# A change to a kernel

A Trainium2 kernel in raw Bass. Each change is traced through the code before it is run; then its result is given, and at the end why.

## The inputs

The reference program's inputs, by name, type and shape:

~~~text
x: float32 [4, 256, 256]
ctx_1024: float32 [4, 256, 128]
fside_BxSx2_0: float32 [4, 256, 2]
g_xattn: float32 [2]
g_ffn: float32 [2]
L0_xattn_in_proj_w: float32 [256, 128]
L0_xattn_conv_w: float32 [256, 1, 4]
L0_xattn_conv_b: float32 [256]
L0_xattn_x_proj_w: float32 [40, 256]
L0_xattn_dt_proj_w: float32 [256, 8]
L0_xattn_dt_proj_b: float32 [256]
L0_xattn_A_log: float32 [256, 16]
L0_xattn_D: float32 [256]
L0_ffn_gate_w: float32 [8, 256]
L0_ffn_gate_proj: float32 [8, 176, 256]
L0_ffn_up_proj: float32 [8, 176, 256]
L0_ffn_down_proj: float32 [8, 256, 176]
L1_xattn_Wq: float32 [256, 256]
L1_xattn_Wkv: float32 [128, 512]
L1_xattn_Wout: float32 [256, 256]
L1_xattn_bout: float32 [256]
L1_ffn_W_gate: float32 [16, 256]
L1_ffn_W_qkv: float32 [768, 256]
~~~

## The kernel

This version passes the check below. Parts that the changes do not touch are left out, as marked.

~~~python
from contextlib import ExitStack
import concourse.bass as bass
from concourse import mybir
F32 = mybir.dt.float32
BF16 = mybir.dt.bfloat16
I32 = mybir.dt.int32
ALU = mybir.AluOpType
ACT = mybir.ActivationFunctionType
AX = mybir.AxisListType
P = 128
B, L, C = 4, 256, 256
T = B * L // P
# ... lines 13 to 34 left out
LAG = 2
# ... lines 36 to 39 left out
def flamingo_program(nc, d, out):
    ctx = ExitStack()
    with ctx:
# ... lines 43 to 45 left out
        def S(name):
            if name not in sems:
                sems[name] = ctx.enter_context(nc.semaphore(name))
            return sems[name]
# ... lines 50 to 141 left out
        esp = second[:, 0, :].rearrange("p (b f) -> p b f", b=2)
        ssp = second[:, 1, :].rearrange("p (b f) -> p b f", b=2)
        fsp = second[:, 2, :].rearrange("p (b f) -> p b f", b=2).bitcast(I32)
        yT = xnT
        gate_up_w = at(WEIGHTS, [4 * NF, P])
        downT = at(DOWN, [NF, C])
        hid = at(HID, [NF, 512])
        sg = at(0, [2, L]); ab = at(2 * L, [L])
        PAIR = 2 * 16 * 256 // 2
        slot_at = [BCAT, PAIR, WEIGHTS, 0]
        assert BCAT + PAIR <= WEIGHTS
        Pb = [at(WEIGHTS + PAIR + 1024 * n, [4 * 256]) for n in range(4)]
        assert WEIGHTS + PAIR + 4096 <= HID
        qs = [at(n, [16, 256], BF16) for n in slot_at]
        ks = [at(n + 2048, [16, 256], BF16) for n in slot_at]
        qs2 = [at(n, [H2, 256], BF16) for n in slot_at]
        qx2 = [at(n + 2048, [H2, 256], BF16, rows=19) for n in slot_at]
        ks2 = sb("ks2", [P, NT], BF16)
        kx2 = sb("kx2", [19, NT], BF16)
        twT = kx2[0:8, :].bitcast(F32)
        def tw_tile(q, f):
            if f < 5:
                return at(3 * L + L * f, [L])
            if q:
                return at(2048 + L * (f - 5), [L])
            return wq1[:, f - 5, :] if f < 7 else tw_rest(f - 7)
        def tw_rest(n):
            return wq2[:, n, :] if n < 2 else ks2[:, :].bitcast(F32)[:, L * (n - 2):L * (n - 1)]
        mx = sb("mx", [P, 2, 2, 16])
        mb = sb("mb", [P, 2, 16], BF16)
        mr = sb("mr", [P, 2, 16])
        tmpq_of = [k2T[:, :, 0:512], xn[:, 4:8, :].rearrange("p (k a) c -> p k (a c)", k=2)]
        m3 = sb("m3", [P, 2, 2, 48])
        mrow = sb("mrow", [48, 2, 256], BF16)
        rec = sb("rec", [P, T, 16])
        kt = [xn[:, 4 * h:4 * h + 4, :].rearrange("p t c -> p (t c)")[:, 0:4 * 147]
              .rearrange("p (t r) -> p t r", t=4) for h in range(2)]
        kb = sb("kb", [P, T, D2], BF16)
        qr, osb, attn = k1T, k2T, xn
        kd = nc.dram_tensor("kd", (H1, 3, 3, D1, NT), BF16, kind="Internal").ap()
        qd = nc.dram_tensor("qd", (H1, 3, D1, NT), BF16, kind="Internal").ap()
        q2d = nc.dram_tensor("q2d", (H2, 3, D2, NT), BF16, kind="Internal").ap()
        bcd = nc.dram_tensor("bcd", (B, 2, NS, L), F32, kind="Internal").ap()
        twd = nc.dram_tensor("twd", (B, E, L), F32, kind="Internal").ap()
        gl = sb("gl", [P, T, H2])
        gi = sb("gi", [P, T, H2]); gm = sb("gm", [P, T]); gt = sb("gt", [P, T, H2]); gs = sb("gs", [P, T])
        kvp = cosT[:, :].rearrange("p (a b) -> p a b", a=2)
        ksv = sb("ksv", [P, T, 2, D2])
        fin = sinT[:, 0:2 * C].rearrange("p (a b) -> p a b", a=2)
        psum = ctx.enter_context(nc.psum_tensor("psum", [P, 8, 512], F32))
        def bank(i, n=1):
            return psum[:, i:i + n, :].rearrange("p a b -> p (a b)")
        def state(i):
            return bank(2 * (i % 2), 2)
        block = ctx.enter_context(nc.Block())
        xt = d["x"].rearrange("b (t p) c -> p (b t) c", p=P)
        ot = out.rearrange("b (t p) c -> p (b t) c", p=P)
        def batch_of(u):
            return 2 * (u // 4) + u % 2
        def half_of(u):
            return u // 2 % 2
        def m_loaded(u):
            return 48 * (u // RING + 1)
# ... lines 205 to 211 stand in the diff
                maxima_at[s, i0 + c] = range(n, n + counts[c])
# ... lines 213 to 219 stand in the diff
                return 4 * prob_of[s - 1] + 3 if s - 1 in prob_of else None
            return 4 * prob_of[s] + i // 2 - 1 if i % 2 == 0 and s in prob_of else None
# ... lines 222 to 228 stand in the diff
            return 6 + (NF * q + NF - 1) % 2
        def tw_group(f):
            return f // 4
        tw_groups = [[f for f in range(NF) if f // 4 == n] for n in range(3)]
        def experts_of(f):
            cut = (f * P // FD + 1) * FD - f * P
            return [(f * P // FD, 0, min(cut, P))] + ([(f * P // FD + 1, cut, P)] if cut < P else [])
        def tw_loads(n):
            return 16 * sum(len(experts_of(f)) for f in tw_groups[n])
        @block.sync
        def _(sp):
            def load(dst, name, s):
                sp.dma_start(dst, d[name]).then_inc(S(s), 16)
            load(win, "win", "ld_w")
            for half in range(2):
                sp.dma_start(ctxT[:, HT * half:HT * half + HT], d["ctxT"][:, HT * half:HT * half + HT])\
                  .then_inc(S(f"ld_ctx{half}"), 16)
                if half == 0:
                    sp.dma_start(x[:, :, :], xt).then_inc(S("ld_x"), 16)
            load(xproj, "xproj", "ld_small")
            load(dtw, "dtw", "ld_small")
            load(dtb[:, :], "dtb", "ld_small")
            for dst, name in ((pos, "pos"), (ident[:, :], "ident"), (ecs, "ecs"), (wk1, "wk1"), (wk2, "wk2"), (wv, "wv")):
                load(dst, name, "ld_kv")
            for n, name in enumerate(("gateT", "upT")):
                for k in range(2):
                    sp.dma_start(gate_up_w.rearrange("p (f n k) c -> p f n k c", n=2, k=2)[:, :, n, k, :],
                                 d[name][:, k, :].rearrange("p (f c) -> p f c", f=NF)).then_inc(S("ld_moe"), 16)
            def store_bc(half):
                sp.wait_ge(S("xd_copied"), half + 1)
                sp.dma_start(bcd[2 * half:2 * half + 2].rearrange("b a n t -> (a n) b t"),
                             xd[0:2 * NS, half, :].rearrange("p (b t) -> p b t", b=2)).then_inc(S("bc_stored"), 16)
            def load_b(i):
                q, n = i // PAIRS, 2 * (i % PAIRS)
                if i % (2 * PAIRS) == 0:
                    sp.wait_ge(S("bc_stored"), 16 * (q // 2 + 1))
                if i >= BCR:
                    sp.wait_ge(S("dBu_ready"), i - BCR + 1)
                sp.dma_start(Bs[i % BCR], bcd[q][0, n:n + 2, :].unsqueeze(0).to_broadcast([P, 2, L]))\
                  .then_inc(S(f"b_slot{i % BCR}"), 16)
            def load_c(i):
                q, n = i // PAIRS, 2 * (i % PAIRS)
                if i >= BCR:
                    sp.wait_ge(S("prod_ready"), i - BCR + 1)
                sp.dma_start(Cs[i % BCR], bcd[q][1, n:n + 2, :].unsqueeze(0).to_broadcast([P, 2, L]))\
                  .then_inc(S(f"c_slot{i % BCR}"), 16)
            def store_tw(q):
                sp.wait_ge(S("twT_ready"), q + 1)
                sp.dma_start(twd[q], twT[:, L * (q % 2):L * (q % 2) + L]).then_inc(S("tw_stored"), 16)
                sp.wait_ge(S("tw_stored"), 16 * (q + 1))
            def load_tw(q, n):
                if q:
                    sp.wait_ge(S("hid_ready"), NF * q)
                for f in tw_groups[n]:
                    for e, p0, p1 in experts_of(f):
                        sp.dma_start(tw_tile(q, f)[p0:p1, :], twd[q][e].unsqueeze(0).to_broadcast([p1 - p0, L]))\
                          .then_inc(S(f"tw_group{n}"), 16)
            def store_k(c):
                sp.wait_ge(S("k_parts"), (2, 4, 6)[c])
                for a in range(3):
                    for k in range(2):
                        sp.dma_start(kd[16 * k:16 * k + 16, c, a, :, :], parts[:, c, k, :])\
# ... lines 291 to 344 left out
            def load_m(u):
                sp.wait_ge(S("m_copied"), u + 1)
# ... lines 347 to 372 left out
            for u in range(LAG, UNITS):
                if u + LAG < UNITS:
                    sp.wait_ge(S("lt"), 8 * (u - LAG + 1))
                    sp.wait_ge(S("logit"), 16 * (u - LAG + 1))
                    load_k(u + LAG)
                    if u == LAG:
                        load_m(u)
                        store_q(1, 0)
                    load_q(u + LAG)
                    if u == LAG:
                        store_q(1, 1)
                if u > LAG:
# ... lines 385 to 397 left out
            def load_m2(b):
                sp.wait_ge(S("m_copied"), UNITS + b + 1)
# ... lines 400 to 414 left out
        def _(pe):
# ... lines 416 to 488 left out
            for i in range(PAIRS):
# ... lines 490 to 495 left out
                for j in ctx_jobs_of.get(i, ()):
# ... lines 497 to 568 left out
            def maxima1(u, i, jj):
                qt, g = i // 4, i % 4
                for j in range(2):
                    h = 4 * g + 2 * jj + j
                    m = pe.matmul(psum[:, jj, 256 * j:256 * j + 256],
                                  qs[u % RING][0:ROWS1, h, P * qt:P * qt + P],
                                  ks[u % RING][0:ROWS1, h, :], start=True, stop=True)
                return m
            def turn_m(u, at):
                pe.wait_ge(S("m_parts"), u + 1)
                for qt in range(2):
                    m = pe.transpose(psum[0:48, at, P * qt:P * qt + P], m3[:, u % 2, qt, :], ident[:, :])
# ... lines 581 to 586 left out
            def early_maxima(n):
                if n == 0:
                    pe.wait_ge(S("q_out"), 4)
                maxima(n)
            pe.wait_ge(S("ld_moe"), 64)
            pe.wait_ge(S("ld_down"), 16)
            for q in range(3):
                router(q)
                for f in range(NF):
                    if f == TURN_W:
                        turn_weights(q)
                    gate_up(q, f)
                    if q == 2 and f in (5, 7):
                        pe.wait_ge(S("twT_ready"), 3)
                        if f == 7:
                            pe.wait_ge(S("n2_out"), 1)
                        turn_half(0, (f - 5) // 2, 4)
                    if q == 2 and f == 9:
                        pe.wait_ge(S("n2_out"), 2)
                        pe.wait_ge(S("ld_late"), 16 * 11)
                        q_half(0, 0, 0, 4)
                    if f < 2:
                        if f or q == 0:
                            add_state(PAIRS * (q + 1) + f)
                    if f - 2 in unit_after:
                        add_state(PAIRS * (q + 1) + unit_after[f - 2])
                if q < 2:
                    pe.wait_ge(S("twT_ready"), q + 1)
                    add_input(q + 2)
                else:
                    pe.wait_ge(S("q_out"), 1)
                    q_half(0, 1, 0, 4)
                for t in range(2):
                    down(q, t)
                if q < 2:
                    add_state(PAIRS * (q + 2))
            pe.wait_ge(S("prod_ready"), SCANS)
            router(3)
            for f in range(NF):
                if f == TURN_W:
                    turn_weights(3)
                gate_up(3, f)
                if f < 2:
                    q_half(0, f, 1, 2 + f)
                if f >= MAX0:
                    for n in range(2 * (f - MAX0), 2 * (f - MAX0) + 2):
                        early_maxima(n)
            for t in range(2):
                down(3, t)
            pe.wait_ge(S("ld_heads"), 32)
            def weighed_values(G):
                u = G // 4
                pe.wait_ge(S("prob"), 2 * G + 2)
                if G:
                    pe.wait_ge(S("o_copied"), G)
                for kt in range(2):
                    q0 = P * kt if u >= UNITS else 0
                    for j in range(4):
                        v = values1(G, kt, j) if u < UNITS else va2[:, 2 * (u - UNITS) + kt, :]
                        m = pe.matmul(psum[32 * j:32 * j + 32, 6, q0:256], v,
                                      Pb[2 * (G % 2) + kt][:, (256 - q0) * j:(256 - q0) * (j + 1)],
                                      start=(kt == 0), stop=(kt == 1), skip_group_check=True,
                                      tile_position=(0, 32 * j))
# ... lines 650 to 656 stand in the diff
                    m = pe.transpose(psum[:, 7, P * g:P * g + P], osb[:, u % 2, 256 * g + P * qt:256 * g + P * qt + P],
                                     ident[:, :])
                m.then_inc(S("o_turned"), 1)
            def turn_maxima(s, u):
                if s == LAG:
                    pe.wait_ge(S("x2"), 4)
# ... lines 663 to 669 stand in the diff
                    pe.wait_ge(S("x3"), 2)
                if s == 11:
                    pe.wait_ge(S("a_out1"), 2)
                turn_m(u, 7)
            def project(half, c, at):
                for t in range(4 * half + 2 * c, 4 * half + 2 * c + 2):
                    dst = psum[:, at, C * (t % 2):C * (t % 2) + C]
                    for k in range(2):
                        pe.matmul(dst, xnT[:, k, P * t:P * t + P], wout[:, k, :], start=(k == 0), stop=False)
                    m = pe.matmul(dst, onesr[:, :], bout[:, :], start=False, stop=True)
                m.then_inc(S("proj1"), 1)
            def gate_logits(half, at):
                for t in range(4 * half, 4 * half + 4):
                    for k in range(2):
                        m = pe.matmul(psum[:, at, H2 * (t % 4):H2 * (t % 4) + H2], xnT[:, k, P * t:P * t + P],
                                      wg16[:, k, :], start=(k == 0), stop=(k == 1))
                m.then_inc(S("gate_logit"), 1)
            def q2_half(half, k, at):
                for kk in range(2):
                    m = pe.matmul(bank(at), wqkv[:, kk, P * k:P * k + P], xnT[:, kk, 512 * half:512 * half + 512],
                                  start=(kk == 0), stop=(kk == 1))
                m.then_inc(S("q2_proj"), 1)
            def keys_values(t, at):
                for kk in range(2):
                    m = pe.matmul(bank(at), xnT[:, kk, P * t:P * t + P], wqkv[:, kk, C:3 * C],
                                  start=(kk == 0), stop=(kk == 1))
                m.then_inc(S("kv_proj"), 1)
            def turn_keys(half, at):
                pe.wait_ge(S("kt_ready"), half + 1)
                for t in range(4):
                    pe.transpose(psum[:, at, P * t:P * t + P], kt[half][:, t, 0:P], ident[:, :])
                    m = pe.transpose(psum[0:19, at + 1, P * t:P * t + P], kt[half][:, t, P:P + 19], ident[:, :])
# ... lines 702 to 711 stand in the diff
                    pe.wait_ge(S("o_norm"), 10)
                    pe.wait_ge(S("a_out0"), 2)
                    project(0, 0, 7)
# ... lines 715 to 721 stand in the diff
                        project(1, c, c)
                if p == 2:
                    pe.wait_ge(S("max"), 16 * (UNITS + 2 * half))
                    pe.wait_ge(S("x3"), 2 * half + 2)
                    for k in range(2):
                        turn_half(half, k, k, "xn3", "n3_turned")
                if p == 3:
                    pe.wait_ge(S(f"n3_out{half}"), 2)
                    gate_logits(half, 1)
                    q2_half(half, 0, 0)
                if p == 4:
                    pe.wait_ge(S("gl_read"), half + 1)
                    q2_half(half, 1, 1)
                if p == 5:
                    for n in range(2):
                        pe.wait_ge(S("q2_read"), 2 * half + n + 1)
                        keys_values(4 * half + n, n)
                if p == 6:
# ... lines 740 to 746 stand in the diff
                if 0 <= job < 6:
                    if job == 0:
                        pe.wait_ge(S("m_copied"), 2)
                    if job == 1:
                        pe.wait_ge(S("n2_out"), 3)
                    if job == 2:
                        pe.wait_ge(S("n2_out"), 4)
                    if job > 2:
                        pe.wait_ge(S("q_out"), 4 + job - 2)
                    if job < 2:
                        turn_half(1, job, 7)
                    else:
                        q_half(1, job % 2, (job - 2) // 2, 7)
            def probs1(u, g, kt, at):
                for j in range(4):
                    m = pe.matmul(psum[:, at + j // 2, 256 * (j % 2):256 * (j % 2) + 256],
                                  ks[u % RING][0:ROWS1 + 3, 4 * g + j, P * kt:P * kt + P],
                                  qs[u % RING][0:ROWS1 + 3, 4 * g + j, :], start=True, stop=True)
                return m
            def values1(G, kt, j):
                h = (2 * batch_of(G // 4) + kt) * H1 + 16 * half_of(G // 4) + 4 * (G % 4) + j
                return vflat[:, V1 * h:V1 * h + 32]
            def ready2(b):
                pe.wait_ge(S("ks_out"), 2 * (b // 2) + 2)
                pe.wait_ge(S(f"q_slot{b}"), 48 * (UNITS // RING) + 64)
            def maxima2(b, i, jj):
                qt, g = i // 4, i % 4
                n = P * (qt + 1)
                o = psum[:, jj, 0:2 * n]
                for j in range(2):
                    h = 4 * g + 2 * jj + j
                    pe.matmul(o[:, n * j:n * j + n], qs2[b][:, h, P * qt:P * qt + P],
                              ks2[:, L * b:L * b + n], start=(j == 0), stop=False, skip_group_check=True)
                m = pe.matmul(o.rearrange("p (j k) -> p j k", j=2)[:, :, n - P:n], identb[:, :], maskA[:, :, P:2 * P],
                              start=False, stop=True, skip_group_check=True)
                return m
            def probs2(b, g, kt, at):
                q0 = P * kt
                n = 256 - q0
                for jj in range(2):
                    h = 4 * g + 2 * jj
                    o = psum[:, at + jj, 0:2 * n]
                    pe.matmul(o, ks2[:, L * b + q0:L * b + q0 + P], qs2[b][:, h:h + 2, q0:256],
                              start=True, stop=False, skip_group_check=True)
                    pe.matmul(o, kx2[:, L * b + q0:L * b + q0 + P], qx2[b][:, h:h + 2, q0:256],
                              start=False, stop=False, skip_group_check=True)
                    m = pe.matmul(o.rearrange("p (j k) -> p j k", j=2)[:, :, 0:P], identb[:, :], maskB[:, :, 0:P],
                                  start=False, stop=True, skip_group_check=True)
                return m
            for s in STEPS:
# ... lines 797 to 803 stand in the diff
                    if now is not None:
                        n = 8 * now + i
                        if i == 0:
                            pe.wait_ge(S(f"m_slot{now % RING}"), m_loaded(now))
                        if n >= 2:
                            pe.wait_ge(S("prob"), n - 1)
                        if now < UNITS:
                            m = probs1(now, i // 2, i % 2, 2 + 2 * (i % 2))
# ... lines 812 to 818 stand in the diff
                    if i in (2, 4) and s - 1 in prob_of:
                        turn_values(s, prob_of[s - 1], i // 2 - 1)
                    side(s, i)
        def rotate_step(eng, step, half, k, n):
            hs = slice(512 * half, 512 * half + 512)
            q, p2, count = qr[:, k, hs], tmpq_of[half][:, k, :], 3 * half
            def done(ins, c):
                ins.then_inc(S(f"q_parts{k}"), 1)
                eng.wait_ge(S(f"q_parts{k}"), count + c + 1)
            if n == 0:
                eng.wait_ge(S("k_stored"), 288)
                eng.wait_ge(S("q_out"), 4 * half + 2 * k + 2)
                step(eng.tensor_tensor(q, q, cosT[:, hs], ALU.mult))
            if n == 1:
                step(eng.tensor_tensor(p2, p2, sinT[:, hs], ALU.mult))
            if n == 2:
                step(eng.tensor_tensor(q, q, p2, ALU.add))
            if n == 3:
                done(eng.tensor_copy(parts[:, 0, k, hs], q), 0)
            if n == 4:
                step(eng.tensor_tensor(q, q, parts[:, 0, k, hs], ALU.subtract))
            if n == 5:
                done(eng.tensor_copy(parts[:, 1, k, hs], q), 1)
            if n == 6:
                eng.tensor_tensor(parts[:, 2, k, hs], q, parts[:, 1, k, hs], ALU.subtract)\
                    .then_inc(S(f"q_parts{k}"), 1)
        def rotate(eng, step, half, k):
            for n in range(7):
                rotate_step(eng, step, half, k, n)
        @block.scalar
        def _(act):
            chain = [0]
            def link(ins):
                chain[0] += 1
                ins.then_inc(S("act_chain"), 1)
                act.wait_ge(S("act_chain"), chain[0])
            def rstd_half(half, n=2):
                hs = slice(4 * half, 4 * half + 4)
                act.wait_ge(S(f"mv{n}"), half + 1)
                link(act.activation(lnv[:, hs], mv[:, hs, 1], ACT.Ln, bias=consts[:, 0:1]))
                act.activation(rstd[:, hs], lnv[:, hs], ACT.Exp, scale=-0.5).then_inc(S(f"rstd{n}"), 1)
            def turned_out(half, k, at):
                act.wait_ge(S("n2_turned"), 2 * half + k + 1)
                act.activation(xnT[:, k, 512 * half:512 * half + 512], bank(at), ACT.Copy).then_inc(S("n2_out"), 1)
            def q_out(half, n, k, at):
                act.wait_ge(S("q_proj"), 4 * half + 2 * k + n + 1)
                if half == n == k == 0:
                    act.wait_ge(S("k_parts"), 6)
                dst = tmpq_of[half][:, k, :] if n else qr[:, k, 512 * half:512 * half + 512]
                act.activation(dst, bank(at), ACT.Copy).then_inc(S("q_out"), 1)
            def m_out(u, at):
                act.wait_ge(S("m_turned"), u + 1)
                if u >= 2:
                    act.wait_ge(S(f"m_slot{(u - 2) % RING}"), m_loaded(u - 2))
                act.activation(mrow[:, u % 2, :], psum[0:48, at, 0:256], ACT.Copy).then_inc(S("m_copied"), 1)
            def load(dst, name, s):
                act.dma_start(dst, d[name]).then_inc(S(s), 16)
            load(convw, "convw", "ld_conv")
            load(convb[:, :], "convb", "ld_small")
            act.preload_act_table_set(SILU_TANH)
            for dst, name in ((consts[:, :], "consts"), (negA[:, :, :], "alog"), (Dp[:, :], "dp"),
                              (gates[:, :], "gates")):
                load(dst, name, "ld_small")
# ... lines 882 to 978 left out
            for i in range(PAIRS - 1):
# ... lines 980 to 991 left out
                for j in ctx_jobs_of.get(i + 1, ()):
# ... lines 993 to 1063 left out
                        second_weight(q)
                    if f in unit_after and PAIRS * (q + 1) + unit_after[f] + 1 < SCANS:
                        i = PAIRS * (q + 1) + unit_after[f] + 1
                        decay(i)
                        if i == PAIRS + 3:
                            series_add(3)
                        if i in (21, 22, 24):
                            key_cast((21, 22, 24).index(i))
                    if q == 2 and f == 3:
                        act.wait_ge(S("shift_ready"), 2)
                        for t in range(4):
                            act.activation(xn[:, t, :], x[:, t, :], ACT.Identity, bias=shift[:, t:t + 1],
                                           scale=rstd[:, t:t + 1]).then_inc(S("xn2"), 1)
                    if q == 2 and f in (6, 8):
                        turned_out(0, (f - 6) // 2, 4)
                    if q == 2 and f == 10:
                        q_out(0, 0, 0, 4)
                if q < 2:
                    decay(PAIRS * (q + 2) + 1)
                if q == 0:
                    act.preload_act_table_set(SILU_TANH)
                    gate_y(1)
                if q == 1:
                    key_cast(3)
                if q == 2:
                    q_out(0, 1, 0, 4)
                act.preload_act_table_set(LN_EXP)
                rstd_first(q + 1)
                normalise(q + 1)
                n1_out(q + 1)
                if q < 2:
                    decay(PAIRS * (q + 2) + 2)
                if q == 1:
                    rstd_half(0)
            act.preload_act_table_set(SILU_TANH)
            for f in range(NF):
                if f == TURN_W:
                    weights_out(3)
                step(3, f)
                if f == 0:
                    second_weight(3)
                if f < 2:
                    q_out(0, f, 1, 2 + f)
            act.preload_act_table_set(LN_EXP)
            m_out(0, 5)
            rstd_half(1)
            def gate_exp(half):
                act.wait_ge(S("gdiff"), half + 1)
                hs = slice(4 * half, 4 * half + 4)
                act.activation(gt[:, hs, :], gt[:, hs, :], ACT.Exp).then_inc(S("gexp"), 1)
            def keys_out(half, at):
                act.wait_ge(S("ks_turned"), half + 1)
                hs = slice(512 * half, 512 * half + 512)
                act.activation(ks2[:, hs], bank(at), ACT.Copy).then_inc(S("ks_out"), 1)
                act.activation(kx2[:, hs], psum[0:19, at + 1, :], ACT.Copy).then_inc(S("ks_out"), 1)
            def half_out(half, k, at, turned, done):
                act.wait_ge(S(turned), 2 * half + k + 1)
                act.activation(xnT[:, k, 512 * half:512 * half + 512], bank(at), ACT.Copy).then_inc(S(done), 1)
            def q2_high(half, k, at):
                if k == 0:
                    act.wait_ge(S("q_stored"), 96 * (half + 1))
                act.wait_ge(S("q2_proj"), 2 * half + k + 1)
                act.activation(parts[:, 0, k, 512 * half:512 * half + 512], bank(at), ACT.Copy)\
# ... lines 1127 to 1134 stand in the diff
                    for k in range(2):
                        half_out(half, k, k, "n3_turned", f"n3_out{half}")
                if p in (3, 4):
# ... lines 1138 to 1144 stand in the diff
                    turned_out(1, job, 7)
                if 2 <= job < 6:
                    q_out(1, job % 2, (job - 2) // 2, 7)
            for s in STEPS:
                now = prob_of.get(s)
                for i in range(8):
                    if (s, i) in turn_at:
                        m_out(turn_at[s, i], 7)
                    if now is not None:
                        n, g, kt = 8 * now + i, 4 * now + i // 2, i % 2
                        act.wait_ge(S("lt"), n + 1)
                        if g >= 2:
                            act.wait_ge(S("o_sum"), g - 1)
                        wide = 512 - 256 * kt if now >= UNITS else 512
                        act.activation(Pb[2 * (g % 2) + kt][:, 0:2 * wide].rearrange("p (a b) -> p a b", a=2),
                                       psum[:, 2 + 2 * kt:4 + 2 * kt, 0:wide], ACT.Exp,
                                       scale=float(D1 if now < UNITS else D2) ** -0.5).then_inc(S("prob"), 1)
                    G = value_at(s, i)
                    if G is not None:
                        act.wait_ge(S("o_sum"), G + 1)
                        if G >= 8 and G % 4 == 0:
                            act.wait_ge(S("o_turned"), 2 * (G // 4 - 1))
                        act.activation(osb[:, G // 4 % 2, 256 * (G % 4):256 * (G % 4) + 256], psum[:, 6, 0:256],
                                       ACT.Copy).then_inc(S("o_copied"), 1)
                    side(s, i)
        @block.gpsimd
        def _(pool):
            chain = [0]
            def link(ins):
                chain[0] += 1
                ins.then_inc(S("pool_chain"), 1)
                pool.wait_ge(S("pool_chain"), chain[0])
            pool.memset(small_c[:, :], SMALL)
            pool.memset(vflat[:, :], 1.0).then_inc(S("vaug_ones"), 1)
            pool.wait_ge(S("ld_kv"), 16 * 6)
            a4 = ang.rearrange("p t (s a i) -> p t s a i", s=2, a=2)
            for s in range(2):
                for i in range(2):
                    last = pool.tensor_scalar(a4[:, :, s, :, i], pos, 10000.0 ** (-i / 2), 0.0, ALU.mult, ALU.add)
            link(last)
            for s in range(2):
                c8 = slice(4 * s, 4 * s + 4)
                last = pool.tensor_scalar(rnd[:, :, c8], ang[:, :, c8], 1.0 / 6.283185307179586,
                                          0.25 if s == 0 else 0.0, ALU.mult, ALU.add)
            link(last)
            link(pool.tensor_scalar(rnd, rnd, 1.0, ROUND, ALU.mult, ALU.add))
            link(pool.tensor_scalar(rnd, rnd, ROUND, 1.0, ALU.subtract, ALU.mult))
            for part in (TWO_PI_HI, TWO_PI_LO):
                link(pool.tensor_scalar(trig, rnd, -part, 0.0, ALU.mult, ALU.add))
                link(pool.tensor_tensor(ang, ang, trig, ALU.add))
            link(pool.tensor_scalar(ang[:, :, 0:4], ang[:, :, 0:4], 1.0, 1.5707963267948966, ALU.mult, ALU.add))
            pool.tensor_scalar(ang, ang, PI_IN, -PI_IN, ALU.min, ALU.max).then_inc(S("ang_ready"), 1)
            dst = cv[1][:, 0, :].rearrange("p (b l) -> p b l", b=2)
            for j in range(KCONV - 2, -1, -1):
                o = KCONV - 1 - j
                pool.wait_ge(S("tap_done"), 4 + KCONV - 1 - j)
                m = pool.tensor_tensor(dst[:, :, o:L], dst[:, :, o:L],
                                       taps[j].rearrange("p (b l) -> p b l", b=2)[:, :, 0:L - o], ALU.add)
                if j:
                    link(m)
            m.then_inc(S("conv_added"), 1)
            def feed(i):
                if i % (2 * PAIRS) == 0:
# ... lines 1208 to 1224 left out
            def rope_keys(i):
                n = {12: 0, 14: 1, 17: 2, 18: 3, 19: 4, 20: 5, 23: 7, 24: 8, 26: 10, 27: 11}.get(i, -1)
# ... lines 1227 to 1254 left out
            for i in range(1, SCANS):
# ... lines 1256 to 1260 left out
                if q >= 0:
                    for f in weighed.get(p, ()):
# ... lines 1263 to 1307 left out
        def _(v):
# ... lines 1309 to 1416 left out
            def maxima(n):
                u, i, jj = n // 16, n % 16 // 2, n % 2
                qt, g = i // 4, i % 4
                w = P * (qt + 1) if u >= UNITS else 256
# ... lines 1421 to 1424 left out
                v.tensor_reduce(mx[:, u % 2, qt, h:h + 2], psum[:, jj, 0:2 * w].rearrange("p (j k) -> p j k", j=2),
# ... lines 1426 to 1515 left out
                if f >= MAX0:
                    for n in range(2 * (f - MAX0), 2 * (f - MAX0) + 2):
                        maxima(n)
            for n in range(16, 32):
                maxima(n)
            second_residual(3)
            half_stats(1, 2, 6)
            def finish1(u, qt):
                t, k = 2 * batch_of(u) + qt, half_of(u)
                v.wait_ge(S("o_turned"), 2 * u + qt + 1)
                o = bank(7).rearrange("p (h e) -> p h e", e=32)
                link(v.reciprocal(rec[:, t, :], o[:, :, D1]))
                v.tensor_tensor(attn[:, t, P * k:P * k + P].rearrange("p (h e) -> p h e", e=D1), o[:, :, 0:D1],
                                rec[:, t, :].unsqueeze(2).to_broadcast([P, 16, D1]), ALU.mult)\
                 .then_inc(S("o_norm"), 1)
            def best_head(half, at):
                hs = slice(4 * half, 4 * half + 4)
                v.wait_ge(S("gate_logit"), half + 1)
                v.tensor_copy(gl[:, hs, :], psum[:, at, 0:4 * H2].rearrange("p (t e) -> p t e", t=4))\
                 .then_inc(S("gl_read"), 1)
                v.wait_ge(S("gl_read"), half + 1)
                first_best(gl[:, hs, :], gm[:, hs], gi[:, hs, :], gt[:, hs, :], gs[:, hs], rank16[:, :], H2, 4)
                v.tensor_tensor(gt[:, hs, :], gl[:, hs, :], bc_of(gm[:, hs], H2, 4), ALU.subtract)\
                 .then_inc(S("gdiff"), 1)
            def best_weight(half):
                hs = slice(4 * half, 4 * half + 4)
                v.wait_ge(S("gexp"), half + 1)
                link(v.tensor_reduce(gs[:, hs], gt[:, hs, :], AX.X, ALU.add))
                link(v.reciprocal(gm[:, hs], gs[:, hs]))
            def q2_rest(half, k, at):
                hs = slice(512 * half, 512 * half + 512)
                v.wait_ge(S("q2_high"), 2 * half + k + 1)
                v.tensor_tensor(qr[:, k, hs], bank(at), parts[:, 0, k, hs], ALU.subtract).then_inc(S("q2_read"), 1)
            def keys_values(t, at):
                g4 = kvp[:, t % 2, :].rearrange("p (s h e) -> p s h e", s=2, h=H2)
                v.wait_ge(S("kv_proj"), t + 1)
                v.tensor_tensor(g4, bank(at).rearrange("p (s h e) -> p s h e", s=2, h=H2),
                                gi[:, t, :].unsqueeze(1).unsqueeze(3).to_broadcast([P, 2, H2, D2]), ALU.mult)\
                 .then_inc(S("kv_read"), 1)
                v.wait_ge(S("kv_read"), t + 1)
                v.tensor_reduce(ksv[:, t, :, :], g4.rearrange("p s h e -> p s e h"), AX.X, ALU.add)\
                 .then_inc(S("kv_summed"), 1)
                v.wait_ge(S("kv_summed"), t + 1)
                v.tensor_scalar(va2[:, t, 0:D2], ksv[:, t, 1, :], gm[:, t:t + 1], None, ALU.mult)
            def key_stack(half):
                hs = slice(4 * half, 4 * half + 4)
                v.memset(va2[:, hs, D2:32], 1.0)
                key = ksv[:, hs, 0, :]
                for c in range(3):
                    if c < 2:
                        link(v.tensor_copy(kb[:, hs, :], key))
                        src = kb[:, hs, :]
                    else:
                        src = key
                    for a in range(3):
                        r = D2 * (3 * c + a)
                        v.tensor_copy(kt[half][:, :, r:r + D2], src)
                    if c < 2:
                        link(v.tensor_tensor(key, key, kb[:, hs, :], ALU.subtract))
                v.memset(kt[half][:, :, 144:147], 1.0).then_inc(S("kt_ready"), 1)
            def side(s, i):
                if (s, i) == (LAG, 7):
                    rotate(v, link, 1, 0)
# ... lines 1579 to 1585 stand in the diff
                if p == 1:
                    half_apply(half, 3)
                if p == 3:
                    best_head(half, 1)
                if p in (3, 4):
                    q2_rest(half, p - 3, p - 3)
                if p == 5:
                    best_weight(half)
                if p in (5, 6):
                    for n in range(2):
                        keys_values(4 * half + 2 * (p - 5) + n, n)
                if p == 7:
                    key_stack(half)
            def finish2(b, qt):
                t = 2 * b + qt
                v.wait_ge(S("o_turned"), 2 * UNITS + t + 1)
                o = bank(7).rearrange("p (h e) -> p h e", e=32)
                link(v.reciprocal(rec[:, t, :], o[:, :, D2]))
                f = fin[:, t % 2, :]
                v.tensor_tensor(f.rearrange("p (h e) -> p h e", e=D2), o[:, :, 0:D2],
                                rec[:, t, :].unsqueeze(2).to_broadcast([P, H2, D2]), ALU.mult)\
                 .then_inc(S("o_norm"), 1)
                v.wait_ge(S("o_norm"), 2 * UNITS + t + 1)
                m = v.scalar_tensor_tensor(x[:, t, :], f, tg[:, 3:4], x[:, t, :], ALU.mult, ALU.add)
                if t % 2:
                    m.then_inc(S("fin_ready"), 1)
            for s in STEPS:
                for i in range(8):
                    for n in maxima_at.get((s, i), ()):
                        maxima(n)
                    if i in (3, 5) and s - 1 in prob_of:
                        now, qt = prob_of[s - 1], (i - 3) // 2
                        (finish1(now, qt) if now < UNITS else finish2(now - UNITS, qt))
                    side(s, i)
def kernel(**inputs):
    import ml_dtypes
    import numpy as np
    import concourse.bacc as bacc
    from concourse.bass_utils import run_bass_kernel_spmd as run
    bf = ml_dtypes.bfloat16
    g = {k: np.ascontiguousarray(v) for k, v in inputs.items()}
    a = {}
    def rows(w_t, k=2):
        return w_t.reshape(k, P, -1).transpose(1, 0, 2)
    a["x"] = g["x"]
    a["ctxT"] = g["ctx_1024"].reshape(NT, CTX).T
    a["win"] = g["L0_xattn_in_proj_w"].T
    a["pos"] = g["fside_BxSx2_0"].reshape(T, P, 2).transpose(1, 0, 2)
    a["convw"] = rows(g["L0_xattn_conv_w"].reshape(C, KCONV))
    a["convb"] = g["L0_xattn_conv_b"].reshape(2, P).T
    order = list(range(RANK, RANK + 2 * NS))
    a["xproj"] = rows(g["L0_xattn_x_proj_w"][order * 3 + list(range(RANK))].T)
    a["dtw"] = g["L0_xattn_dt_proj_w"].T
    a["dtb"] = g["L0_xattn_dt_proj_b"].reshape(2, P).T
    a["alog"] = rows(g["L0_xattn_A_log"])
    a["dp"] = g["L0_xattn_D"].reshape(2, P).T
    gates = np.stack([g["g_xattn"][0], g["g_xattn"][1], g["g_ffn"][0], g["g_ffn"][1]])
    a["gates"] = np.broadcast_to(gates, (P, 4))
    swap = np.arange(C).reshape(-1, 2)[:, ::-1].reshape(-1)
    wkv = g["L1_xattn_Wkv"]
    a["wk1"] = wkv[:, :C]
    a["wk2"] = wkv[:, :C][:, swap]
    a["wv"] = wkv[:, C:]
# ... lines 1649 to 1695 left out
~~~

## The check

Each version is built for the chip and then run in the instruction-level simulator with its race detector on. The run must end, and the outputs must be finite and agree with the reference within bounds. A version can fail by a data race, a semaphore race, a deadlock, NaN or inf, wrong values, a read of memory that it has not written, or a refusal by the build. The simulator fills memory that was never written with NaN and refuses most reads of bytes that still belong to an earlier tile. The race detector takes semaphore waits and drains, with what follows from them, as order. Queue order serves between TensorE's matmuls and transposes, except in the row-tile case below; on another engine it does not order a compute instruction's write after an earlier compute instruction's read, whatever the distance. It also counts as data races, when nothing orders them, two engines on one PSUM bank and 32-partition quadrant, reads included; two matmuls from different row tiles of one tiling mode into one bank and quadrant; and two Pool instructions in which different Q7 cores both read or both write the same 16 partitions, the cores being counted from each operand's start partition. A wait on an engine's compute instruction covers its earlier compute instructions. Most reads of SBUF or PSUM bytes last written under another tensor's name are refused, padding included.

## Change 1, to the kernel above

~~~diff
--- before.py
+++ after.py
@@ -205,7 +205,7 @@
         ctx_jobs_of = {2: (0,), 3: (1,), 4: (2, 3), 5: (4, 5), 6: (6, 7), 7: (8, 9)}
         unit_after = {1: 2, 2: 3, 4: 4, 5: 5, 7: 6, 8: 7}
         maxima_at = {(v, i): range(16 * v + 2 * i, 16 * v + 2 * i + 2) for v in range(LAG, UNITS) for i in range(8)}
-        for v, s, i0, counts in ((8, 9, 1, (2, 3, 3, 3, 3, 2)), (9, 10, 0, (2,) * 8), (10, 12, 2, (4,) * 4),
+        for v, s, i0, counts in ((8, 9, 4, (4,) * 4), (9, 10, 0, (2,) * 8), (10, 12, 3, (4,) * 4),
                                  (11, 13, 0, (6, 4, 4, 2))):
             for c in range(len(counts)):
                 n = 16 * v + sum(counts[:c])
@@ -213,7 +213,7 @@
         prob_of = {s: s - LAG for s in range(LAG, UNITS + LAG)}
         prob_of.update({11: 8, 12: 9, 13: 10, 14: 11})
         turn_at = {(v + 1, 1): v for v in range(1, UNITS)}
-        turn_at.update({(10, 1): 8, (11, 1): 9, (12, 7): 10, (13, 6): 11})
+        turn_at.update({(10, 3): 8, (11, 1): 9, (12, 7): 10, (13, 6): 11})
         STEPS = range(LAG, 16)
         def value_at(s, i):
             if i == 0:
@@ -222,7 +222,7 @@
         def half_at(s):
             return 0 if s < 8 else 1
         def side_place(s, i):
-            return (0, 8 * (s - 8) + i) if s < 11 else (1, 8 * (s - 11) + i - 1)
+            return (0, 8 * (s - 8) + i - 1) if s < 11 else (1, 8 * (s - 11) + i)
         def y_bank(q):
             return 4 + q % 2
         def down_bank(q):
@@ -650,7 +650,7 @@
                 m.then_inc(S("o_sum"), 1)
             def turn_values(s, u, qt):
                 pe.wait_ge(S("o_copied"), 4 * u + 4)
-                pe.wait_ge(S("m_copied"), {9: 8, 10: 9, 12: 10, 13: 11, 14: 12, 15: 12}.get(s, s))
+                pe.wait_ge(S("m_copied"), {9: 8, 10: 8 + qt, 12: 10, 13: 11, 14: 12, 15: 12}.get(s, s))
                 if u or qt:
                     pe.wait_ge(S("o_norm"), 2 * u + qt)
                 for g in range(4):
@@ -663,7 +663,7 @@
                 elif s == LAG + 1:
                     pe.wait_ge(S("q_out"), 8)
                 else:
-                    pe.wait_ge(S("o_norm"), {10: 14, 11: 16, 12: 18, 13: 20}.get(s, 2 * (s - LAG - 1)))
+                    pe.wait_ge(S("o_norm"), {10: 15, 11: 16, 12: 18, 13: 20}.get(s, 2 * (s - LAG - 1)))
                 if s == 7:
                     pe.wait_ge(S("a_out0"), 2)
                 if s == 8:
@@ -702,10 +702,10 @@
                 m.then_inc(S("ks_turned"), 1)
             def side(s, i):
                 half, p = side_place(s, i)
-                if (s, i) in ((6, 6), (10, 6)):
+                if (s, i) in ((6, 6), (10, 5)):
                     pe.wait_ge(S("o_norm"), 8 * (half_at(s) + 1))
                     turn_half(half_at(s), 0, 7, None, "a_turned")
-                if (s, i) in ((6, 7), (10, 7)):
+                if (s, i) in ((6, 7), (10, 6)):
                     pe.wait_ge(S(f"a_out{half_at(s)}"), 1)
                     turn_half(half_at(s), 1, 7, None, "a_turned")
                 if (s, i) == (7, 6):
@@ -715,7 +715,7 @@
                 if (s, i) == (7, 7):
                     pe.wait_ge(S("x3"), 1)
                     project(0, 1, 7)
-                if (s, i) == (11, 0):
+                if (s, i) == (10, 7):
                     pe.wait_ge(S("max"), 16 * 10)
                     pe.wait_ge(S("a_out1"), 2)
                     for c in range(2):
@@ -740,7 +740,7 @@
                     for n in range(2):
                         pe.wait_ge(S("kv_read"), 4 * half + n + 1)
                         keys_values(4 * half + n + 2, n)
-                if p == 8:
+                if p == 9:
                     pe.wait_ge(S("kv_read"), 4 * half + 4)
                     turn_keys(half, 0)
                 job = 8 * (s - LAG) + i - 3
@@ -797,7 +797,8 @@
                 now = prob_of.get(s)
                 for i in range(8):
                     turns = maxima_at.get((s, i), ())
-                    for n in turns[:(len(turns) + 1) // 2]:
+                    ahead = len(turns) if (s, i) == (13, 0) else (len(turns) + 1) // 2
+                    for n in turns[:ahead]:
                         maxima(n)
                     if (s, i) in turn_at:
                         turn_maxima(s, turn_at[s, i])
@@ -812,7 +813,7 @@
                         else:
                             m = probs2(now - UNITS, i // 2, i % 2, 2 + 2 * (i % 2))
                         m.then_inc(S("lt"), 1)
-                    for n in turns[(len(turns) + 1) // 2:]:
+                    for n in turns[ahead:]:
                         maxima(n)
                     if value_at(s, i) is not None:
                         weighed_values(value_at(s, i))
@@ -1127,8 +1128,8 @@
                    .then_inc(S("q2_high"), 1)
             def side(s, i):
                 half, p = side_place(s, i)
-                if (s, i) in ((6, 6), (6, 7), (10, 6), (10, 7)):
-                    half_out(half_at(s), i - 6, 7, "a_turned", f"a_out{half_at(s)}")
+                if (s, i) in ((6, 6), (6, 7), (10, 5), (10, 6)):
+                    half_out(half_at(s), i - 6 + half_at(s), 7, "a_turned", f"a_out{half_at(s)}")
                 if p == 0:
                     rstd_half(half, 3)
                 if p == 2:
@@ -1138,7 +1139,7 @@
                     q2_high(half, p - 3, p - 3)
                 if p == 4:
                     gate_exp(half)
-                if p == 8:
+                if p == 9:
                     keys_out(half, 0)
                 job = 8 * (s - LAG) + i - 3
                 if 0 <= job < 2:
@@ -1579,7 +1580,7 @@
                 half, p = side_place(s, i)
                 if (s, i) in ((7, 6), (7, 7)):
                     residual(1, "proj1", (7,), 1, "x3", 2 * (i - 6))
-                if (s, i) == (11, 0):
+                if (s, i) == (10, 7):
                     residual(2, "proj1", (0, 1), 1, "x3", 4)
                 if p == 0:
                     half_stats(half, 3)
~~~

### Trace

1. Hunks in diff order.
 - `maxima_at`: unit 8 moves from (9,1..6) to (9,4..7), four each; unit 10 from (12,2..5) to (12,3..6). These use banks 0 and 1.
 - `turn_at`: unit 8 moves from (10,1) to (10,3), in bank 7.
 - `side_place`: half 0 comes one slot later, half 1 one slot earlier.
 - `turn_values`: the `m_copied` wait at s=10 becomes `8 + qt`.
 - `turn_maxima`: the `o_norm` wait at s=10 goes from 14 to 15.
 - PE `side`: the `a_turned` turns move to (10,5) and (10,6), `project(1, c, c)` to (10,7), and `turn_keys` to p=9.
 - PE loop: `ahead` is the full count at (13,0), otherwise the rounded-up half as before.
 - ACT `side`: `half_out` moves to (10,5) and (10,6), `keys_out` to p=9.
 - Vector `side`: `residual(2, ...)` moves to (10,7).

2. Unit numbers. `prob_of` pairs s with s−2 up to `UNITS + LAG`, and then 11:8, 12:9, 13:10, 14:11, so UNITS is 8. `prob_of[9]` is 7, and s=10 has no entry of its own. The vector loop therefore runs `finish1(7, 0)` at (10,3) and `finish1(7, 1)` at (10,5).

3. Do unit 8's maxima at (9,4) find their keys? With `8 * (s - 8) + i - 1`, p=7 is (9,0) and p=9 is (9,2). `key_stack(0)` runs on the vector engine at (9,0); `turn_keys(0, 0)` and `keys_out(0, 0)` run at (9,2). The maxima begin at (9,4), behind PE's `pe.wait_ge(S("kt_ready"), half + 1)` and ACT's two `ks_out` increments. `ready2(0)` wants `ks_out` at 2. No vector maxima sit at (9,0..3), so nothing blocks `key_stack`; this order closes.

4. Half 1. p=0 is now (11,0), p=2 is (11,2), p=7 is (11,7) and p=9 is (12,1). Unit 10's maxima start at (12,3), after `keys_out(1, 0)` at (12,1). There are no unit-9 maxima left at s=11, so banks 0 and 1 are free for the side jobs. `residual(2, ...)` at (10,7) precedes `half_stats(1, 3)` at (11,0) on the vector queue, as it did with (11,0) then (11,1).

5. The index in `half_out(half_at(s), i - 6 + half_at(s), ...)`: (6,6) gives k=0 and (6,7) gives k=1 with half 0; (10,5) gives 5−6+1=0 and (10,6) gives 1 with half 1. The counts match the PE order k=0, k=1, so the index is right.

6. The turn of unit 8 at (10,3), traced on PE. `maxima_at[10, i]` comes from `(9, 10, 0, (2,) * 8)`: n starts at 144, so (10,0) holds 144 and 145, (10,1) holds 146 and 147, (10,2) holds 148 and 149, and (10,3) holds 150 and 151. `ahead` at (10,3) is (2+1)//2 = 1. PE's order there is `maxima(150)`, then `turn_maxima(10, 8)`, and only then `maxima(151)` through `for n in turns[ahead:]`. Nothing from `probs` intervenes, since `now` is None.

7. What does `turn_maxima(10, 8)` wait for? s=10 falls to the else branch: `pe.wait_ge(S("o_norm"), {10: 15, ...})`. Each `finish1(u, qt)` adds one to `o_norm`. Units 0 to 6 give 14, the last at (9,5) with `finish1(6, 1)`. The fifteenth is `finish1(7, 0)`. `finish2` cannot supply it earlier, being for units 8 and up, later on the same vector queue.

8. Where is `finish1(7, 0)` on the vector queue? The loop reads `for n in maxima_at.get((s, i), ()): maxima(n)`, and then `if i in (3, 5) and s - 1 in prob_of`. At (10,3) the vector engine thus does `maxima(150)`, `maxima(151)`, then `finish1(7, 0)`. `maxima(151)` reduces `psum[:, jj, ...]` with jj=1 and must wait for PE's product 151.
 - The wait itself is in lines 1421 to 1424, left out. PE's logit count of 16 per unit shows in `sp.wait_ge(S("logit"), 16 * (u - LAG + 1))`.
 - Without such a wait the reduction would read a bank that PE is still writing, which the passing version cannot have done.

9. Does any path break the ring? PE is blocked on `o_norm` 15 before issuing `maxima(151)`. The vector engine is blocked on product 151 before `finish1(7, 0)`, the only source of `o_norm` 15. The skip could come from an uneven split, but `ahead` is the full length only at (13,0), and (10,3) has two entries. The engines follow their own streams and synchronise only by semaphores, as the Trainium skill's page on the architecture says, so neither wait can be bypassed. The two waits form a cycle.

10. Would the older placement also have met this? At (10,1) the wait was 14, supplied at (9,5), before any s=10 maxima. The other turns: (11,1) wants 16 and s=11 holds no maxima; (12,7) wants 18 and holds none; (13,6) wants 20 with maxima only at (13,0..3). At s=4 to 8 the wait is 2(s−3), met at (s−1,5). Of these turns, only (10,3) waits for a finish in its own slot.

11. Is the state before (10,3) reached? PE at (10,2) runs `turn_values(10, 7, 0)`, which needs `o_copied` 32, `m_copied` 8 and `o_norm` 14. `value_at(10, 0)` gives G = 4·7+3 = 31, whose copy on ACT makes `o_copied` 32. The turn of unit 7 was at (8,1), so `m_copied` is 8. So (10,2) passes and (10,3) is reached.

12. Later places, briefly. At (10,4) `m_copied` 9 would follow `m_out(8, 7)` at (10,3) on ACT. At (10,5) `o_norm` 16 is awaited in `side`, after both maxima of that slot are issued, so that one does not form a ring. At (10,7) `max` 160 is likewise awaited after `maxima(159)`. At (13,0) issuing all six maxima first has vector reductions to follow it in the same order. None of these adds a fault.

13. Weighing. The cycle of steps 6 to 9 depends on no timing: PE holds product 151 behind `o_norm` 15, and the vector engine holds `o_norm` 15 behind product 151. No earlier ordering fault appears in the printed changes. The forecast is a deadlock at (10,3); its only unseen link is the left-out vector wait, which the passing kernel's bank sharing demands.

Verdict before the run: it deadlocks (chance of passing: 4 in 100).

### Result

The version deadlocked.

~~~text
DeadlockException: Deadlock detected!
simulate(): machine quiescent with 17 timeline(s) still parked — deadlock:
  core 0 I-2534: parked on SemWait { wait: SyncWait { sync_type: semaphore, id: 187, ant_name: Some("o_norm"), wait_mode: sem_ge_imm, wait_value: Some(15), wait_reg: None }, receive_overhead_ns: 12 }
  core 0 I-4121: parked on SemWait { wait: SyncWait { sync_type: semaphore, id: 182, ant_name: Some("m_turned"), wait_mode: sem_ge_imm, wait_value: Some(9), wait_reg: None }, receive_overhead_ns: 4 }
  core 0 I-461: parked on SemWait { wait: SyncWait { sync_type: semaphore, id: 140, ant_name: Some("m_copied"), wait_mode: sem_ge_imm, wait_value: Some(9), wait_reg: None }, receive_overhead_ns: 0 }
  core 0 I-4749: parked on SemWait { wait: SyncWait { sync_type: semaphore, id: 180, ant_name: Some("max"), wait_mode: sem_ge_imm, wait_value: Some(160), wait_reg: None }, receive_overhead_ns: 8 }
  core 0 I-5970: parked on SemWait { wait: SyncWait { sync_type: semaphore, id: 146, ant_name: Some("logit"), wait_mode: sem_ge_imm, wait_value: Some(152), wait_reg: None }, receive_overhead_ns: 7 }
[cut]
~~~

## Trying a fix

Step 9 found this ring: I-2534 awaits `o_norm` 15 in `turn_maxima(10, 8)`, and I-5970 awaits `logit` 152, product 151. PE must issue both maxima before that turn. Extending `ahead` to (10, 3) keeps the new placement and the bank 7 wait.

~~~diff
--- before.py
+++ after.py
@@ -798,5 +798,5 @@
                 for i in range(8):
                     turns = maxima_at.get((s, i), ())
-                    ahead = len(turns) if (s, i) == (13, 0) else (len(turns) + 1) // 2
+                    ahead = len(turns) if (s, i) in ((10, 3), (13, 0)) else (len(turns) + 1) // 2
                     for n in turns[:ahead]:
                         maxima(n)
~~~

PE now issues products 150 and 151 before waiting, so the vector engine can run `finish1(7, 0)` and supply `o_norm` 15. Product order, semaphore totals and memory stay unchanged. The later turns await finishes from earlier slots, and `turn_values(10, 7, 1)` follows `m_copied` 9. The main risk is a race or ring behind this one, in left-out synchronisation for the moved side jobs or unit 10; the printed dependencies favour passing. Chance of passing: 84 in 100.

The patched version passed the check.

The run confirms that issuing 150 and 151 before the turn ends the ring, and that the moved side jobs and unit 10's maxima hide no second fault that the check finds; the patched version was not run on a chip. The patch cures the fault and keeps every move of the change. It gives up only the split of (10,3), where 151 stood behind the turn.

## Why change 1 failed

The deciding rule comes from the code: each engine runs its own stream in order, so a wait may not stand ahead of work that the supplier of its count must consume first. In the passing kernel the turn stood at (10,1) and asked `o_norm` for 14, a count that the vector engine supplies at (9,5), before it reduces any product of s=10. A chip would likely hang too, since the streams meet only through semaphores, as the Trainium skill's architecture page states; not run.

The trace in hindsight. The forecast of a deadlock was right, by the right cause; steps 6 to 9 decided it, and they hold. Recounted: 16 · 9 = 144 starts unit 9, so (10,3) holds 150 and 151; seven units of two finishes give 14. Step 8 rested on the left-out wait in vector `maxima`, inferred from the passing kernel's bank sharing; the parked wait on `logit` bears it out. The later places of step 12 lie beyond the stop: the failing run did not reach them, and the passing of the patched version, which keeps those lines, bears them out.

To carry over. When a blocking semaphore wait is moved, or its count is raised, check whether the engine that supplies the awaited count must first consume any work still held behind the wait, in the same slot or a later one.
